# A change to a kernel

A Trainium2 kernel in raw Bass. Each change is traced through the code before it is run; then its result is given, and at the end why.

## The kernel

This version passes the check below. Parts that the changes do not touch are left out, as marked.

~~~python
from contextlib import ExitStack
import concourse.bass as bass
from concourse import mybir
F32 = mybir.dt.float32
BF16 = mybir.dt.bfloat16
I32 = mybir.dt.int32
U32 = mybir.dt.uint32
ALU = mybir.AluOpType
ACT = mybir.ActivationFunctionType
AX = mybir.AxisListType.X
P = 128
D = 256
KC = D // P
NTOK = 64 * 64
NT = NTOK // P
GT = 4
GS = GT * P
NG = NTOK // GS
HEADS = 16
HD = D // HEADS
# ... lines 21 to 30 left out
CHOICES = 8
TD = 16
YB = 8
# ... lines 34 to 45 stand in the diff
class Layer:
    def __init__(self, name, experts, top, hidden, chunks, bias):
        self.name, self.E, self.K, self.H, self.NC, self.bias = name, experts, top, hidden, chunks, bias
        self.MH = hidden // chunks
        self.tiles = -(-(NTOK * top // P + experts - 1) // TD) * TD
# ... lines 51 to 53 left out
L0 = Layer("a", 16, 6, 176, 2, True)
L1 = Layer("b", 64, 8, 96, 1, False)
MT = max(L0.tiles, L1.tiles)
def flamingo(nc, x, ctxT, gates, wqkvT, bqkv, woT, bo, gate0T, gate0b, exp0, exp0b, sh1T, sh3T, sh2T, shb, bs2,
             wkv_w, wkv_u, gate1T, exp1, out):
    qkv_d = nc.dram_tensor("qkv_d", (NG, 3, D, GS), F32).ap()
    o_d = nc.dram_tensor("o_d", (NG, D, GS), F32).ap()
# ... lines 61 to 67 stand in the diff
        def sb_in(stack):
            def sb(name, shape, dt=F32):
                names[name] = names.get(name, 0) + 1
                return stack.enter_context(nc.sbuf_tensor(f"{name}_{names[name]}", shape, dt))
            return sb
        def sem(name):
            return ctx.enter_context(nc.semaphore(name))
        sb = sb_in(ctx)
# ... lines 76 to 79 left out
        ident = sb("ident", [P, P])
        ones = sb("ones", [P, P])
        ones_h = sb("ones_h", [P, P], BF16)
        before = sb("before", [P, P], BF16)
        tgate = sb("tgate", [P, 4])
        stats = sb("stats", [P, NT, 6])
        mean = sb("mean", [P, NT])
# ... lines 87 to 96 stand in the diff
        h_y = sb("h_y", [P, YB, D])
        e_xT = h_y[:].rearrange("p (s c a) d -> p s c (a d)", s=2, c=KC)
# ... lines 99 to 125 left out
        def routing(s_, E):
            r = dict(
# ... lines 128 to 130 left out
                idx=s_("r_idx", [P, GT, CHOICES], U32), sl=s_("r_sl", [P, GT, CHOICES]), ie=s_("r_ie", [P, E]),
                cnt=[s_(f"r_cnt{i}", [P, E]) for i in range(2)], K=[s_(f"r_K{i}", [P, E]) for i in range(2)],
# ... lines 133 to 138 stand in the diff
        with ExitStack() as st:
            s_ = sb_in(st)
            s_("h_x", [P, NB, HB, RW])
            r_l = {"a": routing(s_, L0.E)}
# ... lines 143 to 150 stand in the diff
            e_w2 = s_("e_w2", [P, 3, D])
            e_b = s_("e_b", [P, 6])
            e_bs2 = s_("e_bs2", [P, D])
# ... lines 154 to 159 stand in the diff
            s_ = sb_in(st)
            s_("h_x", [P, NB, HB, RW])
            r_l["b"] = routing(s_, L1.E)
            e_g1 = s_("e_g1", [P, KC, L1.E])
            g1_end = nc.sbuf_base
# ... lines 165 to 174 stand in the diff
            h_hT = s_("h_hT", [P, 2, L0.NC, P])
            with ExitStack() as st1:
# ... lines 177 to 192 stand in the diff
            s_ = sb_in(st)
            s_("h_x", [P, NB, HB, RW])
# ... lines 195 to 214 left out
            k_a = s_("k_a", [P, GT, L0.K * D])
            assert nc.sbuf_base <= nc.sbuf_top - big, (nc.sbuf_base, nc.sbuf_top - big)
# ... lines 217 to 229 stand in the diff
        const_ready = sem("const_ready")
# ... lines 231 to 257 left out
        op_done = sem("op_done")
        d_in = sem("d_in")
        bo_in = sem("bo_in")
        gate_in = sem("gate_in")
# ... lines 262 to 268 stand in the diff
        g_tr = sem("g_tr")
# ... lines 270 to 283 left out
        lay = {}
        for L in (L0, L1):
# ... lines 286 to 292 stand in the diff
                u_done=sem(f"u_done{n}"),
# ... lines 294 to 296 left out
                ht_done=sem(f"ht_done{n}"),
# ... lines 298 to 309 stand in the diff
        wk_less = sem("wk_less")
# ... lines 311 to 313 left out
        t_in = [sem(f"t_in{s}") for s in range(2)]
        t_done = sem("t_done")
# ... lines 316 to 325 left out
        k_in = sem("k_in")
# ... lines 327 to 329 left out
        out_st = sem("out_st")
# ... lines 331 to 339 left out
        def tiles_of_groups(L, n):
            return NTOK // NG * L.K // P * n + L.E - 1
        SUM_PARTS = {"a": 6, "b": 5}
        sum_at = {"a": {}, "b": {}}
# ... lines 344 to 346 left out
        for t in range(NT - GT):
# ... lines 348 to 354 stand in the diff
            for part in range(SUM_PARTS["a"]):
                while room.get(j, 0) >= (2 if j % 4 == 3 or late else 1):
# ... lines 357 to 359 left out
        halves = [h_x[:, NB - 1].rearrange("p j c -> p (j c)")[:, 0:CHOICES // 2 * D], s_b[:]]
# ... lines 361 to 367 left out
        def voids_landed(eng, g):
            eng.wait_ge(void0_st[g % 2], 16 * sum(voids_of(i + 1) - voids_of(i) for i in range(2 + g % 2, g + 1, 2)))
# ... lines 370 to 387 stand in the diff
                sp.dma_start(dst, src).then_inc(in_sem, 16)
# ... lines 389 to 397 left out
            def x_load(q):
                part = slice(q * NT // 4, (q + 1) * NT // 4)
                sp.dma_start(x_res[:, part, :], x_v[:, part, :]).then_inc(x_in[q], 16)
# ... lines 401 to 412 left out
            def k_load(g, s):
                for t in range(TB):
                    rows = slice(HD * t, HD * t + HD)
                    sp.dma_start(k_diag[s][rows, t], qk_v[bass.ds(g, 1), 0, t].rearrange("a d h n -> (a d) h n"))\
                      .then_inc(kq_in[s], 16)
            def q_load(g, s):
                for t in range(TB):
                    rows = slice(HD * t, HD * t + HD)
                    sp.dma_start(q_pad[s][rows, HEADS:2 * HEADS],
                                 qk_v[bass.ds(g, 1), 2, t].rearrange("a d h n -> (a d) h n")).then_inc(kq_in[s], 16)
# ... lines 423 to 425 left out
            def v_load(g):
                for t in range(TB):
                    sp.dma_start(v_diag[HEADS * t:HEADS * t + HEADS, t],
                                 v_v[bass.ds(g, 1), 1, t].rearrange("a g d n -> (a g) d n")).then_inc(v_in, 16)
# ... lines 430 to 455 left out
            def attended(g):
                sp.wait_ge(o_st[g % 2], 16 * (g // 2 + 2))
                sp.dma_start(d_o[:, g % 2], od_v[g]).then_inc(o_in[g % 2], 16)
            sp.wait_ge(sc_done, NG)
            attended(0)
            sp.dma_start(d_w[:], woT.rearrange("(c p) n -> p c n", p=P)).then_inc(d_in, 16)
# ... lines 462 to 471 left out
            for g in (2, 3):
                sp.wait_ge(op_done, g - 1)
# ... lines 474 to 478 left out
            for g in range(4, NG):
                sp.wait_ge(op_done, g - 1)
                attended(g)
                e = 4 * (g - 4)
# ... lines 483 to 492 stand in the diff
                    e1 = min(e0 + WB, end)
# ... lines 494 to 534 stand in the diff
                        token_in(t)
# ... lines 536 to 542 stand in the diff
                sp.dma_start(w_v[:, g % 2], ctx_v[g]).then_inc(wk_v[g % 2], 16)
            def residual_out(g):
                sp.wait_ge(wk_yu, g + 1)
                cols = slice(g * GT * D, (g + 1) * GT * D)
                sp.dma_start(x_d[:, cols], x_res[:].rearrange("p t d -> p (t d)")[:, cols]).then_inc(x_st, 16)
            sp.dma_start(w_wu[:, 0:KC], wkv_w).then_inc(wk_in, 16)
            sp.dma_start(w_wu[:, KC:2 * KC], wkv_u).then_inc(wk_in, 16)
# ... lines 550 to 557 stand in the diff
                if g + 2 < NG:
# ... lines 559 to 563 left out
            weights1(weight_parts[1])
# ... lines 565 to 581 stand in the diff
            sp.wait_ge(out_st, 16 * NT)
            end_stage(sp, "I1")
# ... lines 584 to 586 left out
        def _(pool):
            pool.memset(ones[:], 1.0)
# ... lines 589 to 595 stand in the diff
            pool.affine_select(out=before[:], in_=ones_h[:], pattern=[[1, P]], compare_op=ALU.is_gt, fill=0.0,
                               base=0, channel_multiplier=-1)
            def count(ap, pattern, base=0, step=0):
# ... lines 599 to 611 stand in the diff
            pool.dma_start(void_d.rearrange("(n p) c -> p n c", p=P), voids).then_inc(void_in, 16)
# ... lines 613 to 631 left out
            def numbers(L):
                count(r_l[L.name]["ie"][:], [[1, L.E]])
# ... lines 634 to 639 stand in the diff
                        voids_landed(pool, g)
# ... lines 641 to 669 stand in the diff
            for L in (L0, L1):
                for name in ("t_done", "u_done", "ht_done", "d_done"):
                    pe.sem_inc(lay[L.name][name], 2)
# ... lines 673 to 698 left out
            pe.wait_ge(in_sem, 16 * n_load["A"])
# ... lines 700 to 795 left out
            def experts_of_tiles(L, nth):
                pe.wait_ge(tiles_done, nth)
# ... lines 798 to 850 left out
            end_stage(pe, "G0")
            def experts(L, w_all):
# ... lines 853 to 864 stand in the diff
# ... lines 865 to 875 left out
                def down(i, s, e):
                    pe.wait_ge(q["ht_ready"], i + 3)
                    pe.wait_ge(q["y_done"], i + YB - 1)
# ... lines 879 to 885 left out
                def body(b, first):
                    known = list(last)
                    for s in range(TD):
                        j = TD * b + s
                        tr(j, s, b)
                        if not (first and s < 1):
                            up(j - 1, (s - 1) % TD, known[s + 3])
                        if s % 4 == 0:
                            known += four_experts(pe, L, TD // 4 * b + s // 4)
                        if not (first and s < 2):
                            turn(j - 2, (s - 2) % TD)
                        if not (first and s < 3):
                            down(j - 3, (s - 3) % TD, known[s + 1])
                    last[:] = known[TD:]
# ... lines 900 to 911 left out
# ... lines 912 to 918 stand in the diff
                        m = pe.matmul(ps[:, h, :], ident[:], k_a[:, 2 * h:2 * h + 2, k * D:(k + 1) * D],
                                      start=(k == 0), stop=(k == L0.K - 1))
# ... lines 921 to 969 left out
        def _(act):
            act.sem_inc(ot_ready, 1)
            for s in range(2):
                act.sem_inc(o_st[s], 16)
            for L in (L0, L1):
                act.sem_inc(lay[L.name]["t_ready"], 2)
                act.sem_inc(lay[L.name]["ht_ready"], 2)
# ... lines 977 to 1004 left out
            act.wait_ge(in_sem, 16 * n_load["A"])
# ... lines 1006 to 1095 left out
            def experts(L):
                q = lay[L.name]
                h1 = L.H // L.NC
                def tr(i, s):
                    act.wait_ge(q["t_done"], i + 3)
# ... lines 1101 to 1103 left out
                def gate(i, s):
# ... lines 1105 to 1111 left out
                def turn(i, s):
                    act.wait_ge(q["ht_done"], i + 3)
# ... lines 1114 to 1137 stand in the diff
                        tr(j, s)
                        if L is L0 and j >= 4:
                            result(j - 4)
                        if not (first and s < 1):
# ... lines 1142 to 1149 stand in the diff
                n = L.tiles
                gate(n - 1, (n - 1) % TD)
# ... lines 1152 to 1163 left out
            def scaled(g, dst):
                for j in range(GT):
                    t = g * GT + j
                    m = act.activation(dst[:, j, 0:D], x_res[:, t, :], ACT.Identity, bias=mean[:, t:t + 1],
                                       scale=rstd[:, t:t + 1])
# ... lines 1169 to 1174 left out
            def rows_normalised(g):
                act.wait_ge(g_scale, g + 1)
                scaled(g, h_x[:, g % NB]).then_inc(g_norm, 1)
# ... lines 1178 to 1218 left out
        def _(dve):
# ... lines 1220 to 1327 left out
            def normalised_rows(L, g):
                q = lay[L.name]
# ... lines 1330 to 1336 stand in the diff
                for j in range(GT):
# ... lines 1338 to 1349 left out
            def chosen_experts(L, g):
                r, shape, K = r_l[L.name], [P, GT, L.E], L.K
# ... lines 1352 to 1399 left out
            def slots_of(L, g):
# ... lines 1401 to 1404 left out
                cnt0, cnt = r["cnt"][g % 2], r["cnt"][1 - g % 2]
                K0, K = r["K"][g % 2], r["K"][1 - g % 2]
                end0, end = r["end"][g % 2], r["end"][1 - g % 2]
# ... lines 1408 to 1421 left out
                dve.tensor_scalar(r["on"][:], r["new"][:], 0.0, None, ALU.is_gt)
# ... lines 1423 to 1432 left out
                dve.tensor_tensor(r["on"][:], r["on"][:], r["d"][:], ALU.mult)
                dve.drain()
                dve.tensor_tensor(r["s"][:], r["s"][:], r["ge"][:], ALU.add)
                dve.tensor_tensor(r["off"][:], r["off"][:], r["on"][:], ALU.add)
                dve.drain()
                dve.tensor_tensor(r["s"][:], r["s"][:], r["m"][:], ALU.mult)
                dve.scalar_tensor_tensor(r["base"][:], cnt[:], 1.0, r["off"][:], ALU.add, ALU.add)
                dve.drain()
                for j in range(GT):
# ... lines 1442 to 1449 stand in the diff
                dve.tensor_scalar(acc, tile_no[:, 0:n], r["endc"][:, 0:1], None, ALU.is_ge)
# ... lines 1451 to 1455 left out
                dve.wait_ge(tiles_sum, nth)
# ... lines 1457 to 1471 left out
                dve.drain()
# ... lines 1473 to 1481 stand in the diff
                dve.wait_ge(op_done, g + 1)
# ... lines 1483 to 1522 left out
            for g in range(NG):
# ... lines 1524 to 1532 left out
                if g + 2 < NG:
# ... lines 1534 to 1564 stand in the diff
                        dve.tensor_tensor(h_gu[:, s % 2, :], ps[:, 2 + s % 2, 0:2 * L.H],
                                          w_bias[:, bass.ds(e * 2 * L.H, 2 * L.H)], ALU.add).then_inc(q["b_done"], 1)
# ... lines 1567 to 1571 left out
# ... lines 1572 to 1584 stand in the diff
                    for (t, part), j in place_a.items():
# ... lines 1586 to 1590 left out
                def first_add_token(t, part):
# ... lines 1592 to 1598 stand in the diff
                        dve.tensor_tensor(c[:, 0:D], c[:, 0:D], c[:, (part - 1) * D:part * D], ALU.add)
                    elif part == 4:
                        dve.drain()
                        dve.scalar_tensor_tensor(x_res[:, t, :], c[:, 0:D], tgate[:, 2:3], x_res[:, t, :],
                                                 ALU.mult, ALU.add).then_inc(t_done, 1)
                    else:
# ... lines 1605 to 1626 stand in the diff
                    known = last + [None] * TD
                    for s in range(TD):
                        j = TD * b + s
                        if not (first and s < 1):
                            hidden(j - 1, (s - 1) % TD, known[s + 3])
# ... lines 1632 to 1639 stand in the diff
                            pick(j)
                        elif s % HB == 2:
                            place_of(s // HB, j // HB)
                        if L is L1:
# ... lines 1644 to 1667 stand in the diff
            experts(L0)
# ... lines 1669 to 1684 left out
            def row_scales(g):
# ... lines 1686 to 1692 stand in the diff
                return ap.rearrange("p b t -> p (b t)")
# ... lines 1694 to 1732 left out
            def residual(g):
                dve.wait_ge(wk_yt, g + 1)
                dve.scalar_tensor_tensor(group_of(g, x_res), ps[:, 0:2, :].rearrange("p a n -> p (a n)"),
                                         tgate[:, 1:2], group_of(g, x_res), ALU.mult, ALU.add).then_inc(wk_yu, 1)
# ... lines 1737 to 1754 left out
            for g in range(NG + 1):
# ... lines 1756 to 1779 left out
                if g:
# ... lines 1781 to 1792 stand in the diff
# ... lines 1793 to 1798 left out
def kernel(**inputs):
# ... lines 1800 to 1836 left out
    for name, v in feeds.items():
        v = np.ascontiguousarray(v)
        arrays[f"in_{name}"] = v
        args.append(nc.dram_tensor(f"in_{name}", v.shape, mybir.dt.from_np(v.dtype), kind="ExternalInput").ap())
    args.append(nc.dram_tensor("out_x", (NTOK, D), F32, kind="ExternalOutput").ap())
# ... lines 1842 to 1844 left out
~~~

## The check

Each version is built for the chip and then run in the instruction-level simulator with its race detector on. The run must end, and the outputs must be finite and agree with the reference within bounds. A version can fail by a data race, a semaphore race, a deadlock, NaN or inf, wrong values, a read of memory that it has not written, or a refusal by the build. The simulator fills memory that was never written with NaN and refuses most reads of bytes that still belong to an earlier tile.

## Change 1, to the kernel above

~~~diff
--- before.py
+++ after.py
@@ -34,12 +34,12 @@
 HB = 4
 NB = TD // HB
 WB = 8
-CH1 = CHOICES + 1
-META = CHOICES + 2 * CH1
-RW = D + META
+YP = 2
+YS = YB // YP
+RW = D + 2 * CHOICES
 RS = NB
-SUM_ROOM = 8
-NB_OF = {"a": NB, "b": NB - 1}
+SUM_ROOM = {"a": 8, "b": 14}
+FAR = 4096
 ROUND = 12582912.0
 VT = YB
 VE = VT
@@ -61,7 +61,7 @@
     x_d = nc.dram_tensor("x_d", (P, NT * D), F32).ap()
     xs_d = {L.name: nc.dram_tensor(f"xs_{L.name}", (L.tiles * P, RW), F32).ap() for L in (L0, L1)}
     void_d = nc.dram_tensor("void_d", (VE * P, RW), F32).ap()
-    y_d = {L.name: nc.dram_tensor(f"y_{L.name}", (NTOK * CHOICES + VE * P, D), F32).ap() for L in (L0, L1)}
+    y_d = {L.name: nc.dram_tensor(f"y_{L.name}", (L.tiles * P, D), F32).ap() for L in (L0, L1)}
     ctx = ExitStack()
     with ctx:
         names = {}
@@ -87,10 +87,10 @@
         rstd = sb("rstd", [P, NT])
         mean_v = sb("mean_v", [P, NT])
         tmp_t = sb("tmp_t", [P, NT])
-        slot_of = sb("slot_of", [P, NT, CHOICES], I32)
+        slot_of = {L.name: sb(f"slot_of_{L.name}", [P, NT, CHOICES], I32) for L in (L0, L1)}
         tile_no = sb("tile_no", [P, MT])
-        lane = sb("lane", [P, 1])
-        tail = sb("tail", [P, NT, CH1 + 1])
+        batch_end = sb("batch_end", [1, MT // HB])
+        need_w = sb("need_w", [1, MT // HB], I32)
         tile_w = sb("tile_w", [1, MT // 4], I32)
         place = {L.name: sb(f"place_{L.name}", [1, 4]) for L in (L0, L1)}
         tile_ef = sb("tile_ef", [P, MT])
@@ -133,6 +133,8 @@
                 end=[s_(f"r_end{i}", [P, E]) for i in range(2)], off=s_("r_off", [P, E]), base=s_("r_base", [P, E]),
                 lim=s_("r_lim", [P, E]), up=s_("r_up", [P, E]), new=s_("r_new", [P, E]), d=s_("r_d", [P, E]),
                 dg=s_("r_dg", [P, E]), on=s_("r_on", [P, E]), endc=s_("r_endc", [P, NG]),
+                part=s_("r_part", [P, E]), first=s_("r_first", [P, NG]),
+                need=s_("r_need", [1, MT // HB]),
                 acc=s_("r_acc", [P, MT]), acc_h=s_("r_acc_h", [P, MT], BF16), fl=s_("r_fl", [P, MT]),
                 word=s_("r_word", [1, MT // 4]))
             return r
@@ -143,8 +145,6 @@
             hot4 = s_("hot4", [P, GT, L0.K, L0.E])
             hot4p = s_("hot4p", [P, GT, L0.K, L0.E])
             r_gb = s_("r_gb", [P, L0.E])
-            d_w = s_("d_w", [P, KC, D])
-            d_o = s_("d_o", [P, 2, KC, GS])
             e_g0 = s_("e_g0", [P, KC, L0.E])
             e_w1 = s_("e_w1", [P, KC, HS])
             e_w3 = s_("e_w3", [P, KC, HS])
@@ -154,6 +154,9 @@
             e_z = s_("e_z", [P, 2, 2 * D])
             e_sg = s_("e_sg", [P, 2, GS])
             e_h = s_("e_h", [P, 3, GS])
+            d_base = nc.sbuf_base
+            d_w = s_("d_w", [P, KC, D])
+            d_o = s_("d_o", [P, 2, KC, GS])
             g0_end = nc.sbuf_base
             assert g0_end <= k_end
         with ExitStack() as st:
@@ -165,10 +168,9 @@
         with ExitStack() as st:
             s_ = sb_in(st)
             h_x = s_("h_x", [P, NB, HB, RW])
-            h_ix = s_("h_ix", [P, NB * HB], I32)
-            h_oh = s_("h_oh", [P, HB, CH1])
-            h_mw = s_("h_mw", [P, HB, 2, CH1])
-            h_sum = s_("h_sum", [P, NB, HB, 2])
+            h_oh = s_("h_oh", [P, HB, CHOICES])
+            h_mw = s_("h_mw", [P, HB, CHOICES])
+            h_sum = s_("h_sum", [P, NB, HB])
             h_xT = s_("h_xT", [P, 2, KC, P])
             h_sg = s_("h_sg", [P, 2, L0.H])
             h_h = s_("h_h", [P, 2, L0.H])
@@ -177,16 +179,20 @@
                 s1 = sb_in(st1)
                 s_b = s1("s_b", [P, CHOICES // 2 * D])
                 s_x = s1("s_x", [P, 2, D])
+                s_s = s1("s_s", [P, D])
                 if nc.sbuf_base < g1_end:
                     s1("gap1", [P, (g1_end - nc.sbuf_base) // 4])
                 w1_base = nc.sbuf_base
                 w_all1 = s1("w_all1", [P, L1.E * L1.W])
                 in_front = (nc.sbuf_top - big - w1_base) // (L1.W * 4)
             h_gu = s_("h_gu", [P, 2, 2 * L0.H])
+            h_c = s_("h_c", [P, 2, L0.K * D])
+            assert nc.sbuf_base <= d_base
+            s_("gap", [P, (d_base - nc.sbuf_base) // 4])
+            h_e = s_("h_e", [P, 2, HB, RW])
+            assert nc.sbuf_base <= g0_end
+            s_("gap2", [P, (g0_end - nc.sbuf_base) // 4])
             w_bias = s_("w_bias", [P, L0.E * 2 * L0.H])
-            h_c = s_("h_c", [P, 2, L0.K * D])
-            if nc.sbuf_base < g0_end:
-                s_("gap", [P, (g0_end - nc.sbuf_base) // 4])
             w_all0 = s_("w_all0", [P, L0.E * L0.W])
             assert nc.sbuf_base <= nc.sbuf_top - big, (nc.sbuf_base, nc.sbuf_top - big)
         with ExitStack() as st:
@@ -217,13 +223,15 @@
         with ExitStack() as st:
             s_ = sb_in(st)
             s_("h_x", [P, NB, HB, RW])
+            s_("tokens", [P, (w1_base - nc.sbuf_base) // 4])
             c_a = s_("c_a", [P, GT, CHOICES * D])
             c_x = s_("c_x", [P, GT, D])
             assert nc.sbuf_base <= nc.sbuf_top - big
+        x_ring = {"a": [h_e[:, m] for m in range(2)] + [h_x[:, m] for m in range(NB)],
+                  "b": [h_x[:, m] for m in range(NB - 1)]}
         free_first = -(-(w_end - w1_base) // (L1.W * 4))
         weight_parts = [(free_first, in_front), (0, free_first), (in_front, L1.E)]
         stage_done = sem("stage_done")
-        spacer = sem("spacer")
         in_sem = sem("in_sem")
         in_count = [0]
         x_in = [sem(f"x_in{q}") for q in range(4)]
@@ -262,7 +270,6 @@
         shared_in = sem("shared_in")
         void0_st = [sem(f"void0_st{s}") for s in range(2)]
         diag_zero = sem("diag_zero")
-        front_free = sem("front_free")
         g_var = sem("g_var")
         g_std = sem("g_std")
         g_norm = sem("g_norm")
@@ -286,7 +293,9 @@
             n = L.name
             lay[n] = dict(
                 row_st=[sem(f"row_st{n}{s}") for s in range(RS)],
-                x_in=[sem(f"x_in{n}{s}") for s in range(NB_OF[n])],
+                rows_in=sem(f"rows_in{n}"),
+                need_ready=sem(f"need_ready{n}"),
+                x_in=[sem(f"x_in{n}{s}") for s in range(len(x_ring[n]))],
                 ix_ready=sem(f"ix_ready{n}"),
                 t_done=sem(f"t_done{n}"),
                 t_ready=sem(f"t_ready{n}"),
@@ -298,12 +307,14 @@
                 ht_ready=sem(f"ht_ready{n}"),
                 d_done=sem(f"d_done{n}"),
                 y_done=sem(f"y_done{n}"),
-                y_st=[sem(f"y_st{n}{s}") for s in range(YB)],
+                y_st=[sem(f"y_st{n}{s}") for s in range(YS)],
             )
         s_in = [sem(f"s_in{h}") for h in range(2)]
+        s_free = [sem(f"s_free{h}") for h in range(2)]
         sx_in = sem("sx_in")
         s_done = sem("s_done")
         c_in = [sem(f"c_in{j}") for j in range(GT)]
+        cx_in = sem("cx_in")
         c_done = sem("c_done")
         wk_y = sem("wk_y")
         wk_t = sem("wk_t")
@@ -348,7 +359,7 @@
             late = t // GT == NG - 2
             for L in (L0, L1):
                 each = NTOK // NG * L.K // P // GT
-                sum_at[L.name][t] = tiles_of_groups(L, t // GT + 1) + SUM_ROOM + (each - 2 if late else each) * (t % GT)
+                sum_at[L.name][t] = tiles_of_groups(L, t // GT + 1) + SUM_ROOM[L.name] + (each - 2 if late else each) * (t % GT)
             if t >= 2:
                 sum_at["a"][t] = max(sum_at["a"][t], place_a[t - 2, 4] + 1)
             j = max(j, sum_at["a"][t] + (6 if t % GT == 0 and not late else 4))
@@ -370,18 +381,20 @@
         def four_experts(eng, L, q):
             word = eng.value_load(tile_w[0:1, bass.ds(q, 1)], min_val=0, max_val=(1 << 4 * L.bits) - 1)
             return [(word >> L.bits * k) & (L.E - 1) for k in range(4)]
-        ended_by = {"A": 5, "B": 5, "G0": 4, "H0": 4, "M": 4, "H1": 4, "I1": 4}
+        ended_by = {"A": 5, "B": 5, "G0": 3, "H0": 4, "M": 3, "H1": 4, "I1": 4}
         def wait_stage(eng, name):
             eng.wait_ge(stage_done, sum(ended_by[s] for s in stages[:stages.index(name) + 1]))
         def end_stage(eng, name):
             eng.drain().then_inc(stage_done, 1)
             wait_stage(eng, name)
-        def rows_landed(eng, L):
-            for s in range(NB):
-                eng.wait_ge(lay[L.name]["row_st"][s], 16 * GT * L.K * (NG // NB))
-        def results_landed(eng, L):
-            for s in range(YB):
-                eng.wait_ge(lay[L.name]["y_st"][s], 16 * (L.tiles // YB))
+        def results_landed(eng, L, tiles=None):
+            pairs = -(-(tiles or L.tiles) // YP)
+            for s in range(YS):
+                eng.wait_ge(lay[L.name]["y_st"][s], 16 * (-(-(pairs - s) // YS)))
+        def result_free(eng, L, i):
+            if i >= YB and i % YP == 0:
+                p = i // YP
+                eng.wait_ge(lay[L.name]["y_st"][p % YS], 16 * (p // YS))
         @block.sync
         def _(sp):
             def load(dst, src):
@@ -483,10 +496,7 @@
                 if e < L0.E:
                     sp.dma_start(w_all0[:, e * L0.W:(e + 4) * L0.W].rearrange("p (e n) -> p e n", e=4),
                                  exp0[e:e + 4].rearrange("e p n -> p e n")).then_inc(w_in, 16)
-            sp.wait_ge(front_free, 1)
             load(w_bias[:], exp0b.partition_broadcast(P))
-            rows_landed(sp, L0)
-            end_stage(sp, "G0")
             def weights1(part):
                 e0, end = part
                 while e0 < end:
@@ -494,41 +504,50 @@
                     sp.dma_start(w_all1[:, e0 * L1.W:e1 * L1.W].rearrange("p (e n) -> p e n", e=e1 - e0),
                                  exp1[e0:e1].rearrange("e p n -> p e n")).then_inc(w_in, 16)
                     e0 = e1
-            def of_tokens(L):
-                return y_d[L.name][0:NTOK * CHOICES, :].rearrange("(g t p k) d -> g p t (k d)", g=NG, p=P, k=CHOICES)
             out_v = out.rearrange("(t p) d -> t p d", p=P)
             def token_in(t):
-                if t % GT == 0:
-                    n = tiles_of_groups(L1, t // GT + 1)
-                    for s in range(YB):
-                        sp.wait_ge(lay["b"]["y_st"][s], 16 * ((n - s + YB - 1) // YB))
                 if t:
                     sp.wait_ge(s_done, t)
-                of = of_tokens(L1)[t // GT, :, t % GT, :]
-                for h in range(2):
-                    sp.dma_start(halves[h], of[:, h * CHOICES // 2 * D:(h + 1) * CHOICES // 2 * D]).then_inc(s_in[h], 16)
+                    token_out(t - 1)
                 if t >= 2:
                     sp.wait_ge(out_st, 16 * (t - 1))
                 sp.dma_start(s_x[:, t % 2], x_d[:, t * D:(t + 1) * D]).then_inc(sx_in, 16)
-                if t:
-                    token_out(t - 1)
             def token_out(t):
                 sp.dma_start(out_v[t], s_x[:, t % 2]).then_inc(out_st, 16)
             def slots(L):
                 q = lay[L.name]
-                nb = NB_OF[L.name]
+                ring = x_ring[L.name]
+                nb = len(ring)
                 rows = xs_d[L.name].rearrange("(n p) c -> p n c", p=P)
+                y_rows = y_d[L.name].rearrange("(n j p) d -> n p j d", j=YP, p=P)
                 load_at = {}
                 if L is L1:
                     for t, step in sum_at["b"].items():
-                        load_at.setdefault((step - SUM_ROOM + 3) // HB + nb - 1, []).append(t)
+                        load_at.setdefault((step - 1) // HB + nb, []).append(t)
                 n = L.tiles // HB
-                for m in range(max(n, max(load_at, default=0) + 1)):
+                def store(p):
+                    sp.wait_ge(q["y_done"], YB + YP * (p + 1))
+                    sp.dma_start(y_rows[p], h_y[:, YP * (p % YS):YP * (p % YS) + YP]).then_inc(q["y_st"][p % YS], 16)
+                def staged(m):
+                    first = nb - NB if L is L0 else 0
+                    if m >= first:
+                        sp.wait_ge(q["row_st"][m - first], 16 * GT * L.K * (NG // NB))
+                    else:
+                        sp.wait_ge(op_done, NG)
+                sp.wait_ge(q["need_ready"], 1)
+                for m in range(max(n + nb + 1, max(load_at, default=0) + 1)):
+                    if 0 <= m - nb - 1 < n:
+                        for p in range(HB // YP):
+                            store(HB // YP * (m - nb - 1) + p)
                     if m < n:
                         if m >= nb:
                             sp.wait_ge(q["t_done"], HB * (m - nb + 1) + 2)
                             sp.wait_ge(q["ix_ready"], m - nb + 1)
-                        sp.dma_start(h_x[:, m % nb], rows[:, m * HB:(m + 1) * HB, :]).then_inc(q["x_in"][m % nb], 16)
+                        else:
+                            staged(m)
+                        groups = sp.value_load(need_w[0:1, m:m + 1], min_val=1, max_val=NG)
+                        sp.wait_ge(q["rows_in"], groups)
+                        sp.dma_start(ring[m % nb], rows[:, m * HB:(m + 1) * HB, :]).then_inc(q["x_in"][m % nb], 16)
                     if L is L0 and nb <= m < nb + L1.tiles // VT:
                         sp.dma_start(default_rows1[m - nb], default_tiles).then_inc(void1_st, 16)
                     for t in load_at.get(m, []):
@@ -536,7 +555,6 @@
             slots(L0)
             sp.wait_ge(void1_st, 16 * (L1.tiles // VT))
             end_stage(sp, "H0")
-            y_of = of_tokens(L0)
             def context_in(g):
                 if g >= 2:
                     sp.wait_ge(wk_vu, g - 1)
@@ -550,8 +568,6 @@
             sp.dma_start(e_g1[:], gate1T.rearrange("(c p) n -> p c n", p=P)).then_inc(wk_in, 16)
             context_in(0)
             context_in(1)
-            results_landed(sp, L0)
-            sp.dma_start(k_a[:], y_of[NG - 1, :, :, 0:L0.K * D]).then_inc(k_in, 16)
             for g in range(NG):
                 if g:
                     residual_out(g - 1)
@@ -565,17 +581,13 @@
             sp.wait_ge(x_st, 16 * NG)
             sp.wait_ge(g_norm, 2 * NG)
             weights1(weight_parts[2])
-            rows_landed(sp, L1)
-            end_stage(sp, "M")
             slots(L1)
             end_stage(sp, "H1")
-            results_landed(sp, L1)
             sp.wait_ge(s_done, NT - GT)
             token_out(NT - GT - 1)
             for j in range(GT):
                 t = NT - GT + j
-                sp.dma_start(c_x[:, j], x_d[:, t * D:(t + 1) * D]).then_inc(c_in[j], 16)
-                sp.dma_start(c_a[:, j], of_tokens(L1)[NG - 1, :, j, :]).then_inc(c_in[j], 16)
+                sp.dma_start(c_x[:, j], x_d[:, t * D:(t + 1) * D]).then_inc(cx_in, 16)
             for j in range(GT):
                 sp.wait_ge(c_done, j + 1)
                 sp.dma_start(out_v[NT - GT + j], c_x[:, j]).then_inc(out_st, 16)
@@ -589,7 +601,6 @@
             pool.memset(ones_h[:], 1.0)
             voids = k_diag[0][:].rearrange("p t h n -> p (t h n)")[:, 0:VE * RW].rearrange("p (n c) -> p n c", c=RW)
             pool.memset(voids, 0.0)
-            pool.memset(tail[:], 0.0)
             pool.drain()
             pool.affine_select(out=ident[:], in_=ones[:], pattern=[[-1, P]], compare_op=ALU.is_equal, fill=0.0,
                                base=0, channel_multiplier=1)
@@ -599,13 +610,11 @@
                 pool.iota(ap, pattern=pattern, base=base, channel_multiplier=step,
                           allow_small_or_imprecise_dtypes=True)
             count(tile_no[:], [[1, MT]])
-            count(lane[:], [[0, 1]], step=1)
+            count(batch_end[:], [[HB, MT // HB]], base=HB)
             pool.memset(voids[:, :, D:D + CHOICES], -1.0)
-            count(voids[:, :, RW - 1], [[P, VE]], base=NTOK * CHOICES, step=1)
             for L in (L0, L1):
                 for k in range(4):
                     pool.memset(place[L.name][:, k:k + 1], float(1 << L.bits * k))
-            count(tail[:, :, 1:CH1], [[P * CHOICES, NT], [1, CHOICES]], step=CHOICES)
             pool.drain().then_inc(const_ready, 4)
             pool.memset(k_diag[1][:], 0.0)
             pool.memset(v_diag[:], 0.0)
@@ -634,6 +643,9 @@
                 pool.drain().then_inc(const_ready, 1)
             def dispatch(L):
                 q = lay[L.name]
+                def landed(g):
+                    pool.wait_ge(q["row_st"][g % NB], 16 * GT * L.K * (g // NB + 1))
+                    pool.sem_inc(q["rows_in"], 1)
                 for g in range(NG):
                     pool.wait_ge(g_slot, done[L.name] + g + 1)
                     if L is L0 and g >= 2:
@@ -641,29 +653,56 @@
                     for j in range(GT):
                         for k in range(L.K):
                             pool.indirect_dma_start(
-                                xs_d[L.name], bass.IndirectOffsetOnAxis(ap=slot_of[:, g * GT + j, k:k + 1], axis=0),
+                                xs_d[L.name],
+                                bass.IndirectOffsetOnAxis(ap=slot_of[L.name][:, g * GT + j, k:k + 1], axis=0),
                                 h_x[:, g % NB, j, :], None).then_inc(q["row_st"][g % NB], 16)
-            def experts(L):
-                q = lay[L.name]
-                def body(b):
-                    for s in range(TD):
-                        i = TD * b + s
-                        pool.wait_ge(q["y_done"], i + YB + 1)
-                        pool.sem_inc(spacer, 1)
-                        pool.indirect_dma_start(
-                            y_d[L.name], bass.IndirectOffsetOnAxis(ap=h_ix[:, s:s + 1], axis=0),
-                            h_y[:, s % YB, :], None).then_inc(q["y_st"][s % YB], 16)
-                for b in range(0, L.tiles // TD):
-                    body(b)
+                    if g:
+                        landed(g - 1)
+                landed(NG - 1)
+            def choice(L, dst, t, k):
+                tiles = min(-(-tiles_of_groups(L, t // GT + 1) // YP) * YP, L.tiles)
+                return pool.indirect_dma_start(
+                    dst, None, y_d[L.name][0:tiles * P, :],
+                    bass.IndirectOffsetOnAxis(ap=slot_of[L.name][:, t, k:k + 1], axis=0))
+            def first_tokens():
+                for t in range(NT - GT):
+                    if t % GT == 0:
+                        results_landed(pool, L0, tiles_of_groups(L0, t // GT + 1))
+                    if t >= 2:
+                        pool.wait_ge(t_done, t - 1)
+                    for k in range(L0.K):
+                        choice(L0, h_c[:, t % 2, k * D:(k + 1) * D], t, k).then_inc(t_in[t % 2], 16)
+            def last_first_tokens():
+                results_landed(pool, L0)
+                for j in range(GT):
+                    for k in range(L0.K):
+                        choice(L0, k_a[:, j, k * D:(k + 1) * D], NT - GT + j, k).then_inc(k_in, 16)
+            def tokens():
+                half = CHOICES // 2
+                for t in range(NT - GT):
+                    if t % GT == 0:
+                        results_landed(pool, L1, tiles_of_groups(L1, t // GT + 1))
+                    for h in range(2):
+                        if t:
+                            pool.wait_ge(s_free[h], t)
+                        for k in range(half):
+                            choice(L1, halves[h][:, k * D:(k + 1) * D], t, h * half + k).then_inc(s_in[h], 16)
+            def last_tokens():
+                results_landed(pool, L1)
+                for j in range(GT):
+                    for k in range(CHOICES):
+                        choice(L1, c_a[:, j, k * D:(k + 1) * D], NT - GT + j, k).then_inc(c_in[j], 16)
             pool.wait_ge(sc_done, NG)
             numbers(L0)
             end_stage(pool, "B")
             dispatch(L0)
-            experts(L0)
+            first_tokens()
             wait_stage(pool, "H0")
+            last_first_tokens()
             dispatch(L1)
-            experts(L1)
-            results_landed(pool, L1)
+            tokens()
+            wait_stage(pool, "H1")
+            last_tokens()
             wait_stage(pool, "I1")
         @block.tensor
         def _(pe):
@@ -853,12 +892,13 @@
                 q = lay[L.name]
                 h1 = L.H // L.NC
                 def tr(i, s, b):
-                    nb = NB_OF[L.name]
+                    nb = len(x_ring[L.name])
+                    rows = x_ring[L.name][i // HB % nb]
                     if s % HB == 0:
                         pe.wait_ge(q["x_in"][i // HB % nb], 16 * (i // HB // nb) + 16)
                     for c in range(KC):
                         m = pe.transpose(ps[:, s % 2, c * P:(c + 1) * P],
-                                         h_x[:, i // HB % nb, s % HB, c * P:(c + 1) * P], ident[:])
+                                         rows[:, s % HB, c * P:(c + 1) * P], ident[:])
                     m.then_inc(q["t_done"], 1)
                 def up(i, s, e):
                     pe.wait_ge(q["t_ready"], i + 3)
@@ -912,7 +952,7 @@
             experts(L0, w_all0)
             end_stage(pe, "H0")
             def last_choices_summed():
-                pe.wait_ge(k_in, 16)
+                pe.wait_ge(k_in, 16 * GT * L0.K)
                 pe.wait_ge(wk_yu, 2)
                 for h in range(2):
                     for k in range(L0.K):
@@ -1114,24 +1154,13 @@
                     act.wait_ge(q["d_done"], i + 1)
                     act.copy(h_hT[0:h1, s % 2, 0:L.NC, :].rearrange("p j n -> p (j n)"),
                              ps[0:h1, 4 + s % 2, 0:L.NC * P]).then_inc(q["ht_ready"], 1)
-                def token_in(t):
-                    if t % GT == 0:
-                        n = tiles_of_groups(L0, t // GT + 1)
-                        for s in range(YB):
-                            act.wait_ge(lay["a"]["y_st"][s], 16 * ((n - s + YB - 1) // YB))
-                    if t >= 2:
-                        act.wait_ge(t_done, t - 1)
-                    act.dma_start(h_c[:, t % 2], y_tok[t // GT, :, t % GT, 0:L0.K * D]).then_inc(t_in[t % 2], 16)
-                y_tok = y_d["a"][0:NTOK * CHOICES].rearrange("(g j p k) d -> g p j (k d)", j=GT, p=P, k=CHOICES)
-                first_tokens = {step: t for t, step in sum_at["a"].items()} if L is L0 else {}
                 def result(i):
                     s = i % TD
-                    if i >= YB:
-                        act.wait_ge(q["y_st"][s % YB], 16 * (i // YB))
+                    result_free(act, L, i)
                     act.wait_ge(q["ix_ready"], i // HB + 1)
                     act.wait_ge(q["d_done"], i + 3)
                     act.activation(h_y[:, s % YB, :], ps[:, 6 + s % 2, 0:D], ACT.Copy,
-                                   scale=h_sum[:, s // HB, s % HB, 0:1]).then_inc(q["y_done"], 1)
+                                   scale=h_sum[:, s // HB, s % HB:s % HB + 1]).then_inc(q["y_done"], 1)
                 def body(b, first):
                     for s in range(TD):
                         j = TD * b + s
@@ -1142,8 +1171,6 @@
                             gate(j - 1, (s - 1) % TD)
                         if not (first and s < 2):
                             turn(j - 2, (s - 2) % TD)
-                        if j in first_tokens:
-                            token_in(first_tokens[j])
                 act.preload_act_table(ACT.Silu)
                 for b in range(L.tiles // TD):
                     body(b, b == 0)
@@ -1330,7 +1357,6 @@
                 part = slice(g * GT, g * GT + GT)
                 if g >= NB:
                     dve.wait_ge(q["row_st"][g % NB], 16 * GT * L.K * (g // NB))
-                dve.tensor_copy(h_x[:, g % NB, :, RW - CH1 - 1:RW], tail[:, part, :])
                 dve.wait_ge(g_std, done[L.name] + g + 1)
                 dve.reciprocal(rstd[:, part], rstd[:, part])
                 dve.drain()
@@ -1442,8 +1468,22 @@
                     dve.max(r["sl"][:, j, :], r["s"][:, j, :])
                 dve.scalar_tensor_tensor(r["lim"][:], K[:], float(P), cnt[:], ALU.mult, ALU.subtract)
                 dve.drain()
-                dve.tensor_scalar(slot_of[:, g * GT:g * GT + GT, :], r["sl"][:], -1.0, None, ALU.add)\
+                dve.scalar_tensor_tensor(r["part"][:], r["off"][:], 1.0 / P, K[:], ALU.mult, ALU.add)
+                dve.tensor_scalar(slot_of[L.name][:, g * GT:g * GT + GT, :], r["sl"][:], -1.0, None, ALU.add)\
                    .then_inc(g_slot, 1)
+                dve.drain()
+                dve.tensor_reduce(r["first"][:, g:g + 1], r["part"][:], AX, ALU.min)
+            def groups_needed(L):
+                r, n = r_l[L.name], L.tiles // HB
+                need = r["need"][0:1, 0:n]
+                dve.drain()
+                dve.tensor_scalar(need, batch_end[0:1, 0:n], r["first"][0:1, 0:1], 1.0, ALU.is_ge, ALU.add)
+                dve.drain()
+                for g in range(1, NG - 1):
+                    dve.scalar_tensor_tensor(need, batch_end[0:1, 0:n], r["first"][0:1, g:g + 1], need,
+                                             ALU.is_ge, ALU.add)
+                    dve.drain()
+                dve.tensor_copy(need_w[0:1, 0:n], need).then_inc(lay[L.name]["need_ready"], 1)
             def tiles_of_experts(L, nth):
                 r, E, n = r_l[L.name], L.E, L.tiles
                 acc = r["acc"][:, 0:n]
@@ -1473,9 +1513,10 @@
                 dve.tensor_copy(tile_w[:, 0:n // 4], r["word"][0:1, 0:n // 4])
             def no_rows_yet(L):
                 r = r_l[L.name]
-                for ap in (r["cnt"][0], r["K"][0], r["end"][0], r["off"], r["lim"]):
+                for ap in (r["cnt"][0], r["K"][0], r["end"][0], r["lim"]):
                     dve.memset(ap[:], 0.0)
-                dve.memset(r["base"][:], 1.0)
+                dve.memset(r["off"][:], float(P * FAR))
+                dve.memset(r["base"][:], float(P * FAR + 1))
                 if L.K < CHOICES:
                     dve.memset(h_x[:, :, :, D + CHOICES + L.K:D + 2 * CHOICES], 0.0)
             def attended(g):
@@ -1534,31 +1575,28 @@
                     chosen_experts(L0, g + 2)
                 if g + 3 < NG:
                     normalised_rows(L0, g + 3)
+            groups_needed(L0)
             tiles_of_experts(L0, 1)
-            dve.drain().then_inc(front_free, 1)
             end_stage(dve, "G0")
             def experts(L):
                 q = lay[L.name]
-                nb = NB_OF[L.name]
+                nb = len(x_ring[L.name])
                 def compare(i):
                     slot = i // HB % nb
                     dve.wait_ge(q["x_in"][slot], 16 * (i // HB // nb) + 16)
-                    dve.tensor_tensor(h_oh[:, :, 0:CHOICES], h_x[:, slot, :, D:D + CHOICES],
+                    dve.tensor_tensor(h_oh[:], x_ring[L.name][slot][:, :, D:D + CHOICES],
                                       tile_ef[:, bass.ds(i, HB)].unsqueeze(2).to_broadcast([P, HB, CHOICES]),
                                       ALU.is_equal)
                 def pick(i):
                     dve.drain()
-                    dve.tensor_tensor(h_mw[:], h_x[:, i // HB % nb, :, D + CHOICES:RW].rearrange("p j (v k) -> p j v k", v=2),
-                                      h_oh[:].unsqueeze(2).to_broadcast([P, HB, 2, CH1]), ALU.mult)
+                    dve.tensor_tensor(h_mw[:], x_ring[L.name][i // HB % nb][:, :, D + CHOICES:RW], h_oh[:], ALU.mult)
                 def place_of(m, nth):
                     dve.drain()
                     if L is L0 and nth >= NB:
-                        dve.wait_ge(q["y_done"], YB + HB * (nth - 1))
-                    dve.reduce_sum(h_sum[:, m].rearrange("p j v -> p (j v)"),
-                                   h_mw[:].rearrange("p j v k -> p (j v) k"), AX)
-                    dve.drain()
-                    dve.tensor_copy(h_ix[:, HB * m:HB * m + HB], h_sum[:, m, :, 1]).then_inc(q["ix_ready"], 1)
-                    dve.drain()
+                        dve.wait_ge(q["y_done"], YB + HB * (nth - NB + 1))
+                    dve.reduce_sum(h_sum[:, m], h_mw[:], AX).then_inc(q["ix_ready"], 1)
+                    if L is L1:
+                        dve.drain()
                 def hidden(i, s, e):
                     if L.bias:
                         dve.wait_ge(q["u_done"], i + 3)
@@ -1572,13 +1610,11 @@
                     dve.wait_ge(q["s_done"], i + 1)
                     dve.tensor_tensor(h_h[:, s % 2, 0:L.H], src, h_sg[:, s % 2, 0:L.H], ALU.mult)\
                        .then_inc(q["h_done"], 1)
-                def result(i, s, used):
-                    if used is not None:
-                        dve.wait_ge(q["y_st"][s % YB], 16 * used)
-                        dve.sem_inc(spacer, 1)
+                def result(i, s):
+                    result_free(dve, L, i)
                     dve.wait_ge(q["d_done"], i + 3)
                     dve.tensor_scalar(h_y[:, s % YB, :], ps[:, 6 + s % 2, 0:D],
-                                      h_sum[:, s // HB, s % HB, 0:1], None, ALU.mult)\
+                                      h_sum[:, s // HB, s % HB:s % HB + 1], None, ALU.mult)\
                        .then_inc(q["y_done"], 1)
                 adds_at = {}
                 if L is L0:
@@ -1592,7 +1628,7 @@
                     c = h_c[:, t % 2]
                     if part < 2:
                         half, three = slice(part * 384, part * 384 + 384), slice(768 + part * 384, 1152 + part * 384)
-                        dve.wait_ge(t_in[t % 2], 16 * (t // 2) + 16)
+                        dve.wait_ge(t_in[t % 2], 16 * L0.K * (t // 2 + 1))
                         dve.tensor_tensor(c[:, half], c[:, half], c[:, three], ALU.add)
                     elif part < 4:
                         dve.drain()
@@ -1605,22 +1641,25 @@
                         dve.drain()
                         dve.bn_stats(stats[:, t, :], x_res[:, t, :])
                 def add_token(t, part):
-                    gate = tgate[:, 3:4]
                     x_t = s_x[:, t % 2, :]
-                    if part < 2:
-                        a = halves[part]
-                        dve.wait_ge(s_in[part], 16 * t + 16)
+                    if part in (0, 2):
+                        a = halves[part // 2]
+                        dve.wait_ge(s_in[part // 2], 16 * CHOICES // 2 * (t + 1))
                         dve.tensor_tensor(a[:, 0:2 * D], a[:, 0:2 * D], a[:, 2 * D:4 * D], ALU.add)
-                    elif part == 2:
+                    elif part == 1:
+                        a = halves[0]
                         dve.drain()
-                        dve.tensor_tensor(halves[0][:, 0:2 * D], halves[0][:, 0:2 * D], halves[1][:, 0:2 * D], ALU.add)
+                        dve.tensor_tensor(s_s[:], a[:, 0:D], a[:, D:2 * D], ALU.add).then_inc(s_free[0], 1)
                     elif part == 3:
+                        a = halves[1]
                         dve.drain()
-                        dve.tensor_tensor(halves[0][:, 0:D], halves[0][:, 0:D], halves[0][:, D:2 * D], ALU.add)
+                        dve.tensor_tensor(s_s[:], s_s[:], a[:, 0:D], ALU.add)
+                        dve.drain()
+                        dve.tensor_tensor(s_s[:], s_s[:], a[:, D:2 * D], ALU.add).then_inc(s_free[1], 1)
                     else:
                         dve.wait_ge(sx_in, 16 * t + 16)
                         dve.drain()
-                        dve.scalar_tensor_tensor(x_t, halves[0][:, 0:D], gate, x_t, ALU.mult, ALU.add)\
+                        dve.scalar_tensor_tensor(x_t, s_s[:], tgate[:, 3:4], x_t, ALU.mult, ALU.add)\
                            .then_inc(s_done, 1)
                 last = [None] * 4
                 def body(b, first):
@@ -1632,8 +1671,7 @@
                         if L.bias and s % 4 == 0:
                             known[s + 4:s + 8] = four_experts(dve, L, TD // 4 * b + s // 4)
                         if L is L1 and not (first and s < 3):
-                            used = TD // YB * b + (s - 3) // YB
-                            result(j - 3, (s - 3) % TD, None if first and s < 3 + YB else used)
+                            result(j - 3, (s - 3) % TD)
                         if s % HB == 0:
                             compare(j)
                         elif s % HB == 1:
@@ -1644,24 +1682,20 @@
                             for t, part in adds_at.get(j, []):
                                 add_token(t, part)
                     last[:] = known[TD:]
-                dve.memset(h_oh[:], 1.0)
-                dve.drain()
                 body(0, True)
                 for b in range(1, L.tiles // TD):
                     body(b, False)
                 n = L.tiles
-                used = n // YB - 1
                 if L is L1:
-                    result(n - 3, (n - 3) % TD, used)
+                    result(n - 3, (n - 3) % TD)
                 hidden(n - 1, (n - 1) % TD, last[3])
                 if L is L1:
-                    result(n - 2, (n - 2) % TD, used)
-                    result(n - 1, (n - 1) % TD, used)
-                if L is L0:
-                    for j in sorted(adds_at):
-                        if j >= n:
-                            for t, part in adds_at[j]:
-                                first_add_token(t, part)
+                    result(n - 2, (n - 2) % TD)
+                    result(n - 1, (n - 1) % TD)
+                for j in sorted(adds_at):
+                    if j >= n:
+                        for t, part in adds_at[j]:
+                            (first_add_token if L is L0 else add_token)(t, part)
             dve.memset(h_hT[:], 1.0)
             dve.wait_ge(in_sem, 16 * n_load["H0"])
             dve.drain()
@@ -1686,7 +1720,6 @@
                 part = slice(g * GT, g * GT + GT)
                 if g >= NB:
                     dve.wait_ge(lay["b"]["row_st"][g % NB], 16 * GT * L1.K * (g // NB))
-                dve.tensor_copy(h_x[:, g % NB, :, RW - CH1 - 1:RW], tail[:, part, :])
                 dve.wait_ge(g_std, NG + g + 1)
                 scale_of(part).then_inc(g_scale, 1)
             def flat(ap):
@@ -1781,12 +1814,14 @@
                     chosen_experts(L1, g - 1)
                 if g == NG:
                     slots_of(L1, g - 1)
+            groups_needed(L1)
             tiles_of_experts(L1, 2)
             end_stage(dve, "M")
             experts(L1)
             end_stage(dve, "H1")
             for j in range(GT):
-                dve.wait_ge(c_in[j], 32)
+                dve.wait_ge(c_in[j], 16 * CHOICES)
+                dve.wait_ge(cx_in, 16 * GT)
                 dve.tensor_tensor(c_a[:, j, 0:4 * D], c_a[:, j, 0:4 * D], c_a[:, j, 4 * D:8 * D], ALU.add)
                 dve.drain()
                 dve.tensor_tensor(c_a[:, j, 0:2 * D], c_a[:, j, 0:2 * D], c_a[:, j, 2 * D:4 * D], ALU.add)
~~~

### Trace

1. Hunks in order.
- Constants: RW goes from 282 to 272; YP=2, YS=4, SUM_ROOM {8,14}, FAR=4096. `y_d` becomes tile-ordered.
- SBUF: `slot_of` per layer, `batch_end`, `need_w`, `r_part`, `r_first`, `r_need`, `s_s`, `h_e`. `h_c`, `w_bias`, `w_all0`, `d_w`, `d_o` and `c_a` move. `x_ring` has 6 slots for a, 3 for b.
- Semaphores: `rows_in`, `need_ready`, `s_free`, `cx_in`, 4 `y_st` instead of 8; `spacer` and `front_free` go.
- Stages: G0 and M are ended by 3 instead of 4.
- Sync stores results, takes per-batch group counts, and reorders `token_in`. Pool gathers choices. Tensor, Scalar and Vector follow the ring and the new counts.

2. Space. `h_e` is 2·4·272·4 = 8704 bytes inside `d_w`+`d_o` = 2048+8192 = 10240, so `<= g0_end` holds. `w_all0` now starts 22528 bytes above `g0_end`. `L0.W`, HS, `big` and some routing shapes are not printed, so that total cannot be formed.

3. Does `h_e` overwrite live `d_w` or `d_o`? `staged(m)` for m=0,1 runs `sp.wait_ge(op_done, NG)`, the count by which Vector consumes each output projection; all eight are then past reading. For m=2..5 it waits `row_st[m-2]` for 16·4·6·2 = 768, both groups that used that `h_x` slot. `h_c` overlaps G0 buffers, but Pool writes it only after `results_landed`, and results follow G0's end. `w_bias` lies past `g0_end`, and its load is issued after the g loop.

4. Are rows loaded before they are scattered? A 1-based slot is base + rank with base = cnt+1+off, so the open tile is off/P+K-1 and `part` is open+1. `batch_end >= first` therefore means the open tile lies in or before the batch. Groups 0..6 give at most 1+7 = 8 = NG. An expert with no rows holds FAR; its first tile opens after all used tiles, and some existing expert's open tile already lies below. The lines forming `d` are left out; base and off start consistently at P·FAR+1 and P·FAR. `landed(g)` waits its own `row_st` before `rows_in` rises, and group g+4 is issued only after `landed(g)`. That closes the count.

5. `need_w`: Vector writes it, then `need_ready` rises, then Sync loads it. The second layer rewrites it in M, after Sync drained for H0. `batch_end` is 4, 8, ..., 320, written by Pool's iota.

6. Ring reuse. At m=6 Sync waits `t_done` 4·1+2 and `ix_ready` 1; `pick` is drained before the reduce that increments. `place_of` at nth=4 waits y_done 8+4, the batch whose `h_sum` it overwrites. For b, results are on Vector itself and a drain precedes them.

7. Result stores. Pair p goes to `y_st[p%4]`. Tile 8 (p=4) waits `y_st[0]` ≥ 16; tile 9 shares that pair. `results_landed(L0, 39)` gives 20 pairs, five per semaphore. Could pair 20's increments meet the 80? No: its store needs y_done for tile 40, whose `result_free` waits `y_st[0]` ≥ 80. The last L0 wait is 26·16.

8. Deadlock. Group 1 of L0 needs tiles 0..39, stored at m=16 after Scalar's step 43; Vector asks from `hidden` of tile 53. Group 1 of L1 needs tiles 0..95, stored at m=27, after Vector's step 98; Vector asks from 109. Token 0's `s_x` load is at m = 108//4+3 = 30, needing batch 26 stored (Vector step 110) and batch 27 transposed. The exact placement of part 4 of `adds_at` is not printed; five parts starting at 109 leave room. Nothing cyclic shows.

9. Gathers. `t_in` waits 96·(t//2+1), and reuse waits `t_done`. `s_in[h]` waits 64(t+1), and the next gather waits `s_free[h]` ≥ t. `s_s` is written in part 1, extended twice in part 3 and read in part 4, each behind a drain. `halves[0]` is `h_x` slot 3, free because `landed(7)` precedes `tokens()` on Pool. `k_in` is 16·24, a full total. `c_in[j]` is 128 and `cx_in` is waited at its full 64, so partial counts cannot mislead.

10. `token_in` on Sync. The old order was: wait `s_done`, wait `out_st` ≥ 16(t-1), load `s_x[t%2]`, then `token_out(t-1)`. At the wait only outs 0..t-2 had been issued, t-1 of them, so 16(t-1) was their full total. The new order is `sp.wait_ge(s_done, t)`, `token_out(t - 1)`, then `sp.wait_ge(out_st, 16 * (t - 1))`.

By hand:
- t=0: load `s_x[0]`.
- t=1: `s_done` ≥ 1, out 0 is issued reading `s_x[0]`, then `s_x[1]` is loaded. There is no out wait.
- t=2: `s_done` ≥ 2, out 1 is issued, then wait `out_st` ≥ 16, then load `s_x[0]`.

Does anything show out 0 finished before out 1 was issued? `s_done` 2 comes from Vector, whose token-1 add waits `sx_in` 32, the load of `s_x[1]`, not a store. So outs 0 and 1 can both be in flight on `out_st`, and 16 can be met by, say, 8 increments of each. The Trainium skill's page "DMA: Bandwidth & Descriptors" says two DMAs in flight sharing one semaphore let such a wait pass before the first has landed, and that completion is not FIFO per issuing engine.

At t=14 the wait is 208, with 14 outs issued totalling 224; out 12 and out 13 can share the last increments. At t=27 it is 416 against 432.

11. Could time between tokens close step 10? Token steps are mostly 8 apart, but no wait expresses that. The next `out_st` wait sits after the newer out each time, and the final `16 * NT` comes far later. The consequence would be a load into `s_x[t%2]` while out t-2 still reads it. The fault stays open.

12. Weighing. Ring, group-count, gather and store accounting close. The `w_all0` space total cannot be formed and stays a small risk. The `out_st` wait from token 2 on can be met by increments of two different stores, in program order on every schedule; the wait is the first defect, and the overwritten `s_x` is its consequence. The forecast is a semaphore race on `out_st`.

Verdict before the run: it fails with a semaphore race (chance of passing: 22 in 100).

### Result

The version passed the check. It also gave the right result on a Trainium2 chip.

## Why change 1 passed

A near version failed with a data race:

~~~text
RaceCondition: Single-core race (core 0)
WRITE(c_a_1) without proper synchronization with prior op READ(s_x_1) that updates out_st to 448, but this WRITE only waited on out_st >= 432. Both are SDMA packets (numbered per (queue, engine) ring, over the whole run, in the order their producers registered them): prior is packets on HWDGE queue of SP (qSPDynamicHW) engines 0,1,2,3,4,5,6,7,8,9,10,11,12,13,14,15 (#748 on engine 0); current is packets on SWDGE queue 0 (qPoolDynamic) engines 0,1,2,3,4,5,6,7,8,9,10,11,12,13,14,15 (#887 on engine 0): different DMA queues, and nothing but a waited semaphore orders packets across queues. Remedy: w [cut]
[cut]
~~~

From that version to this one:

~~~diff
--- before.py
+++ after.py
@@ -224,4 +224,5 @@
             s_ = sb_in(st)
             s_("h_x", [P, NB, HB, RW])
+            s_("tokens", [P, (w1_base - nc.sbuf_base) // 4])
             c_a = s_("c_a", [P, GT, CHOICES * D])
             c_x = s_("c_x", [P, GT, D])
~~~

The easiest break is after H1. Sync runs `end_stage(sp, "H1")` before `token_out(NT - GT - 1)`, so the 28th output store (16·28 = 448) reads `s_x` after the stage barrier. Pool, released by `wait_stage(pool, "H1")`, gathers into `c_a` and waits only `results_landed(pool, L1)`, never `out_st`.

`s_("tokens", [P, (w1_base - nc.sbuf_base) // 4])` keeps the two apart. `w1_base` is taken after `s_b`, `s_x` and `s_s`, so `c_a` starts behind them, over `w_all1`, whose matmuls end with H1.

The near version lacks only that line. Its 32768-byte-per-partition `c_a` began right after `h_x` and covered `s_x`. The message names this pair: a write of `c_a_1` against the read of `s_x_1` that brings `out_st` to 448, with only 432, or 27 stores, known complete. The 432 likely comes through the `s_x` load of token 27, queued behind the 27th store, whose `sx_in` Vector awaits.

The deciding rule is the message's: only a waited semaphore orders packets across DMA queues. Here disjoint addresses make the order unnecessary.

The trace in hindsight. Steps 10 to 12 went wrong. It took the `out_st` wait for a fault the check must report; the run reported none. The arithmetic stands: at token t the wait for 16(t-1) follows t issued stores. The false step is that outs t-2 and t-1 can both be in flight. Out t-1 waits `s_done` t, Vector's add for token t-1 waits the full `sx_in` count of that token's `s_x` load, and Sync issued that load after out t-2 on the same queue. The DMA skill page says that an engine's semaphore increment lands only after every earlier write from that engine, and the matching 128-partition shapes put store and load on the same 16 engines. So out t-2 has landed before out t-1 is issued, and the warning about two DMAs in flight on one semaphore does not apply. Step 11's claim that no wait expresses the gap between tokens is false for the same reason, and so is step 12's first defect.

The decisive place was never visited. Step 1 noted that `c_a` moves, and step 9 checked only the counts of `c_in`. Nobody asked which bytes lie under `c_a`, or what reads them after H1. The `tokens` spacer together with `token_out(NT - GT - 1)` placed after `end_stage(sp, "H1")` showed it before the run.

To carry over. When a change moves a buffer's writes to another DMA queue, list the transfers still issued after the stage barrier and check that the buffer's bytes avoid theirs or that a semaphore orders them.
